# A change to a kernel

A Trainium2 kernel in raw Bass. Each change is traced through the code before it is run; then its result is given, and at the end why.

## The inputs

From the reference program:

~~~python
kernel_name = 'mk_early_fusion_d1_tok_img768_r4_aaea8b'
~~~

The reference program's inputs, by name, type and shape:

~~~text
x: float32 [8, 3, 96, 96]
txt: float32 [8, 128, 192]
L0_tok_proj_w: float32 [192, 768]
L0_tok_proj_b: float32 [192]
L0_tok_pos_embed: float32 [1, 36, 192]
L0_attn_e: float32 [2, 512, 192]
L0_attn_p: float32 [2, 512, 192]
L0_attn_ln_w: float32 [192]
L0_attn_W_qk: float32 [12, 192]
L0_attn_W_o: float32 [192, 2304]
L0_attn_wte: float32 [50257, 192]
L0_ffn_ln_w: float32 [192]
L0_ffn_w_router: float32 [192, 16]
L0_ffn_wi: float32 [16, 192, 768]
L0_ffn_wo: float32 [16, 768, 192]
~~~

## The kernel

This version passes the check below. Parts that the changes do not touch are left out, as marked.

~~~python
import numpy as np
import concourse.bass as bass
from concourse import mybir
# ... lines 4 to 9 stand in the diff
E0, E1 = 128, EMB - 128
HB = 3
NG = HEADS // HB
WCH = HEADS + HEADS // 2
# ... lines 14 to 18 left out
TOK = NBATCH * SEQ
MAXB = EXP + (TOK - EXP) // T
NSLOT = 4
VOCAB = 50257
WR = 14
# ... lines 24 to 29 stand in the diff
DIV = -(-(1 << 20) // T)
assert (TOK + T) * DIV < 1 << 24 and (TOK + T) * (DIV * T - (1 << 20)) < 1 << 20 and (MAXB + 1) % ZB == 0
D_X, D_BASE, D_RP, D_ROW, DW = 0, EMB, 2 * EMB, 2 * EMB + 1, 2 * EMB + 2
BIG = 1 << 20
C_ID, C_MA, C_MB, C_NA, C_NB, C_NBP = 0, 128, 256, 256 + SEQ, 257 + SEQ, 258 + SEQ
NCST = C_NBP + NBT
C_EM, C_ROW, C_BI = 0, EXP, EXP + SLOTS
C_MAT = C_BI + 1
PAIRS = [(i, b) for i in range(NBT) for b in range(NBATCH) if b * SB < (i + 1) * BP and (b + 1) * SB > i * BP]
M_TRI, M_BB, M_BX, M_BA = 0, 1, 4, 6
NMAT = M_BA + len(PAIRS)
NCST2 = C_MAT + NMAT * 128
NEG = -1e30
GROUPS = [(0, NBATCH - 1, 128), (NBATCH - 1, NBATCH, 128), (NBATCH, SLOTS - 1, BP), (SLOTS - 1, SLOTS, BP)]
def program(nc, patches, projw, projb, pos, txtA, txtB, txtBp, wqk, lnw, lnc, wte, wo_attn,
# ... lines 45 to 47 left out
    X = mybir.AxisListType.X
    ds = bass.ds
    xd = nc.dram_tensor("dispatched", (XROWS + 3 * T, DW), f32).ap()
    ctx = ExitStack()
    with ctx:
        def sb(name, shape, dt=f32):
# ... lines 54 to 56 left out
        def sem(name):
            return ctx.enter_context(nc.semaphore(name))
        cst = sb("cst", [128, NCST])
# ... lines 60 to 65 left out
        hB = sb("hB", [SB, NBATCH, EMB])
        wo_sb = sb("wo_sb", [128, WCH, EMB])
        ws = sb("ws", [128, 2, EMB])
# ... lines 69 to 71 left out
        rstd = sb("rstd", [128, 2, NBATCH])
        nmr = sb("nmr", [128, 2, NBATCH])
# ... lines 74 to 76 left out
        zT = sb("zT", [EC, 2, SEQ])
        w2 = sb("w2", [EC, 2, HEADS])
        Awf = sb("AwA", [128, 2 * HEADS * SA])
        AwA, AwB = Awf[0:EC, :].rearrange("p (k h s) -> p k h s", k=2, h=HEADS), sb("AwB", [EC, 2, HEADS, SB])
# ... lines 81 to 85 left out
        oTA, oTB = sb("oTA", [128, WCH, SA]), sb("oTB", [128, WCH, NBATCH * SB])
        wbuf = sb("wbuf", [128, WBUF * WR * EMB])
        wchunk = [wbuf[:, i * WR * EMB:(i + 1) * WR * EMB] for i in range(WBUF)]
        WIN, WON = 2 * FC * 128, FC * EMB
        wx = [sb(f"wx{q}", [128, WIN + WON]) for q in range(NSLOT)]
# ... lines 91 to 96 stand in the diff
        paf = PA[:, :, :].rearrange("p h s -> p (h s)")
        embT = paf[0:EC, 0:576].rearrange("p (k n) -> p k n", k=2)
        posb, pbb = cS[0:IMG, :], cN[0:IMG, :]
        st6 = sb("st6", [128, 2, NBATCH, 6])
        mv = sb("mv", [128, 2, NBATCH, 2])
# ... lines 102 to 104 left out
        mat32 = payf[:, 0:NMAT * 128]
# ... lines 106 to 130 left out
        avg = sb("avg", [128, 2])
        zeros = sb("zeros", [128, DW])
        ln96, one = sb("ln96", [EC, 2]), sb("one", [128, 1])
        mhalf = sb("mhalf", [128, 32])
        wsum = sb("wsum", [128, EMB])
        nwz = sb("nwz", [128, 2, NBATCH])
        bS = [pb("bS0"), pb("bS1")]
        bT = [pb("bT0"), pb("bT1")]
# ... lines 139 to 151 stand in the diff
        t_ready, t_used = sem("t_ready"), sem("t_used")
        o_ready, o_used, e_ready, e_used = (sem(n) for n in ("o_ready", "o_used", "e_ready", "e_used"))
        j_ready, j_used, jb_ready = sem("j_ready"), sem("j_used"), sem("jb_ready")
        acc_ready, avg_sum, avg_ready, c_ready, c_used = (sem(n) for n in ("acc_ready", "avg_sum", "avg_ready", "c_ready", "c_used"))
        tl_used, vl_ready, vz_ready = (sem(n) for n in ("tl_used", "vl_ready", "vz_ready"))
        rinv_ready, w2_ready = sem("rinv_ready"), sem("w2_ready")
        var_ready, pow_ready, basepar_ready, base_ready = (sem(n) for n in ("var_ready", "pow_ready", "basepar_ready", "base_ready"))
        norm_ready, nT_sum, nT_ready, lg_ready, le_ready, lx_ready = (sem(n) for n in
            ("norm_ready", "nT_sum", "nT_ready", "lg_ready", "le_ready", "lx_ready"))
        oh_ready, rank_ready, kp_ready, grank_ready, pos_ready, tab_ready = (sem(n) for n in
            ("oh_ready", "rank_ready", "kp_ready", "grank_ready", "pos_ready", "tab_ready"))
        jb_used, hc_ready = sem("jb_used"), sem("hc_ready")
        be_ready, be_row = sem("be_ready"), sem("be_row")
# ... lines 165 to 171 left out
        drop_ready, drop_out, pool_seq, ones_ready = (sem(n) for n in ("drop_ready", "drop_out", "pool_seq", "ones_ready"))
        even_stored, odd_stored = sem("even_stored"), sem("odd_stored")
        def is0(b):
            return isinstance(b, int) and b == 0
# ... lines 176 to 206 left out
        wv = wte[0:128 * WR * WCHUNKS, :].rearrange("(p c r) e -> p c (r e)", p=128, c=WCHUNKS)
        block = ctx.enter_context(nc.Block())
        SPR = 5
        TPB = 6
        LAST = NBATCH - 1
        BANK = (1, 0, 0, 1, 0)
        def t_before(b, q):
            if q == "z":
                return TPB * b + 3
# ... lines 216 to 238 stand in the diff
                sp.dma_start(wo_x[q], wo[ds(e, 1)].rearrange("x p c e -> (x p) c e")).then_inc(wox_in[q], 16)
            for q in range(NSLOT):
                weights(q, q)
            sp.wait_ge(scattered, 16 * SLOTS)
# ... lines 243 to 245 left out
            def block_loads(i, q, extra):
                b = i * XBUF + q
                if extra:
                    with sp.If(b + NSLOT < nb):
                        e = sp.value_load(beI[0:1, ds(b + NSLOT - EXP, 1)], min_val=0, max_val=EXP - 1)
                        sp.wait_ge(y_sum, b + 1)
# ... lines 252 to 274 left out
        def _(pool):
# ... lines 276 to 289 left out
            def rsqrt(y, x, k):
                pool.wait_ge(var_ready, k)
                nc.gpsimd.tensor_tensor(y, x, mhalf[0:y.shape[0], 0:x.shape[1] * x.shape[2]].rearrange("p (a b) -> p a b", a=2),
                                        ALU.pow).then_inc(pow_ready, 1)
            rsqrt(rstd[:, :, 0:2], nmr[:, :, 0:2], 1)
            def weigh(b, n, ks, gs=range(4)):
                pool.wait_ge(t_used, n)
                for g in gs:
                    hs, ss, dst = (slice(4 * g, 4 * g + 4), slice(0, SA), AwA) if g < 3 else (slice(0, HEADS), slice(SA, SEQ), AwB)
                    for k in ks:
                        o = dst[:, k, hs, :]
                        nc.gpsimd.tensor_tensor(o, zT[:, k, ss].unsqueeze(1).to_broadcast(list(o.shape)),
                                                w2[:, k, hs].unsqueeze(2).to_broadcast(list(o.shape)),
                                                ALU.mult).then_inc(aw_ready, 1)
            def add_wte(c, s, before):
                if is0(before):
                    pool.wait_ge(wte_first, 16 * WBUF)
                else:
                    pool.wait_ge(wte_in[s], 16 * before)
# ... lines 309 to 314 stand in the diff
                    if r < 3:
                        t, q = PA[:, 4 * r:4 * r + 4, :], rn[:, 4 * r:4 * r + 4]
                    else:
                        q0 = 2 * (r - 3)
# ... lines 319 to 334 stand in the diff
                        weigh(b + 1, t_before(b, "z") + 1, (0, 1), (2,))
                        normalise(b + 1, (0,))
# ... lines 337 to 348 stand in the diff
            nc.gpsimd.tensor_tensor(H[:, j0:j1, :], H[:, j0:j1, :], cN[:, :].unsqueeze(1).to_broadcast([128, j1 - j0, EMB]),
                                    ALU.add).then_inc(hc_ready, 1)
            for g, (j0, j1, n) in enumerate(GROUPS):
                rsqrt(rsq[0:n, :, j0:j1], var[0:n, :, j0:j1], 3 + g)
# ... lines 353 to 374 left out
            def block_step(i, q):
                pool.wait_ge(y_ready, i * XBUF + q + 1)
                pool.sem_inc(pool_seq, 1)
                to_out(ysb[q % 2], yrow[q % 2][:, 0:1], y_out[q % 2])
# ... lines 379 to 397 stand in the diff
                                     ACT.Copy).then_inc(t_used, 1)
            def values(b):
                act.wait_ge(z_ready, 2 * (b + 1))
                if not is0(b):
                    act.wait_ge(e_ready, 4 * b)
                for v, z, n in ((vA, zA, 128), (vB, zB, SB)):
                    nc.scalar.activation(v[0][0:n, 0:E0], z[0:n, 0:E0], ACT.Copy)
                    nc.scalar.activation(v[0][0:n, E0 + E1:E0 + 2 * E1], z[0:n, E0:EMB], ACT.Copy).then_inc(v_ready, 1)
            def exps(b, rounds):
                for r in rounds:
                    act.wait_ge(max_ready, SPR * b + r + 1)
                    bank = bS[r % 2]
                    if r < 3:
                        for j in range(4):
                            h = 4 * r + j
                            last = nc.scalar.activation(PA[:, h, :], bank[:, j * SA:(j + 1) * SA], ACT.Exp,
                                                        bias=negmax[:, h:h + 1], accum_out=lsum[:, h:h + 1])
                    else:
                        for j in range(2):
                            q = 2 * (r - 3) + j
                            last = nc.scalar.activation(PB[:, q, :], bank[0:HB * SB, j * SEQ:(j + 1) * SEQ], ACT.Exp,
                                                        bias=negmax[0:HB * SB, 12 + q:13 + q],
                                                        accum_out=lsum[0:HB * SB, 12 + q:13 + q])
                    last.then_inc(exp_ready, 1)
            def t_copy(b, q):
                act.wait_ge(t_ready, t_before(b, q) + 1)
                dst, src = pt_round(q, 0, bT[BANK[q]])
                nc.scalar.activation(dst, src, ACT.Copy).then_inc(t_used, 1)
            def o_copy(b, g):
                act.wait_ge(o_ready, 4 * b + g + 1)
# ... lines 428 to 439 stand in the diff
                t_copy(b, 2)
                o_copy(b, 1)
                o_copy(b, 2)
                if more:
                    exps(b + 1, (0,))
                t_copy(b, 3)
                t_copy(b, 4)
                if more:
                    exps(b + 1, (1,))
                o_copy(b, 3)
                if more:
# ... lines 451 to 456 stand in the diff
            act.wait_ge(late_in, 16 * 4)
            iteration(0)
            iteration(1)
            act.wait_ge(mat_in, 16)
            nc.scalar.activation(mat[:, :, :].rearrange("p m s -> p (m s)"), mat32, ACT.Copy).then_inc(mat_ready, 1)
# ... lines 462 to 464 left out
            def bases(g):
                act.wait_ge(basepar_ready, g + 1)
                j0, j1, n = GROUPS[g]
                for j in range(j0, j1):
                    nc.scalar.activation(base[0:n, j, :], H[0:n, j, :], ACT.Identity, bias=nmb[0:n, j:j + 1],
                                         scale=rsq1[0:n, j:j + 1]).then_inc(base_ready, 1)
# ... lines 471 to 520 left out
        def _(dve):
            chain = [0]
            def link(ins):
                chain[0] += 1
                ins.then_inc(dve_step, 1)
                dve.wait_ge(dve_step, chain[0])
            def newton(x, y, t):
                link(nc.vector.tensor_tensor(t, y, y, ALU.mult))
                link(nc.vector.tensor_tensor(t, t, x, ALU.mult))
                link(nc.vector.tensor_scalar(t, t, -0.5, 1.5, ALU.mult, ALU.add))
                link(nc.vector.tensor_tensor(y, y, t, ALU.mult))
            nc.vector.memset(ones[:], 1.0).then_inc(ones_ready, 1)
# ... lines 533 to 544 stand in the diff
                bank = (bT[0], bE, bJ, bO[1])[j]
                nc.vector.tensor_tensor(H[0:IMG, 2 * j:2 * j + 2, :],
# ... lines 547 to 561 stand in the diff
                x, y, t = nmr[:, :, b0:b1], rstd[:, :, b0:b1], nwz[:, :, b0:b1]
                dve.wait_ge(pow_ready, k)
                newton(x, y, t)
# ... lines 565 to 570 stand in the diff
                nc.vector.tensor_scalar(zA[:, :], H[:, ds(b, 1), :].rearrange("p b e -> p (b e)"), rstd[:, 0, ds(b, 1)],
                                        nmr[:, 0, ds(b, 1)], ALU.mult, ALU.add).then_inc(z_ready, 1)
                nc.vector.tensor_scalar(zB[0:SB, :], hB[:, ds(b, 1), :].rearrange("p b e -> p (b e)"), rstd[0:SB, 1, ds(b, 1)],
                                        nmr[0:SB, 1, ds(b, 1)], ALU.mult, ALU.add).then_inc(z_ready, 1)
            def row_max(b, r):
                dve.wait_ge(score_ready, SPR * b + r + 1)
                if r < 3:
                    nc.vector.tensor_reduce(negmax[:, 4 * r:4 * r + 4], bS[r % 2][:, :].rearrange("p (h s) -> p h s", h=4),
                                            X, ALU.max, negate=True).then_inc(max_ready, 1)
                else:
                    q = 12 + 2 * (r - 3)
                    nc.vector.tensor_reduce(negmax[0:HB * SB, q:q + 2], bS[r % 2][0:HB * SB, 0:2 * SEQ].rearrange("p (h s) -> p h s", h=2),
                                            X, ALU.max, negate=True).then_inc(max_ready, 1)
            def row_factor(b, r):
                dve.wait_ge(exp_ready, SPR * b + r + 1)
                n, q0, q1, c = (128, 4 * r, 4 * r + 4, C_NA) if r < 3 else (HB * SB, 6 + 2 * r, 8 + 2 * r, C_NB)
                nc.vector.reciprocal(rinv[0:n, q0:q1], lsum[0:n, q0:q1]).then_inc(rinv_ready, 1)
                dve.wait_ge(rinv_ready, SPR * b + r + 1)
                nc.vector.tensor_scalar(rn[0:n, q0:q1], rinv[0:n, q0:q1], cst[0:n, c:c + 1], None, ALU.mult).then_inc(rn_ready, 1)
            def t_low(b, q):
                dve.wait_ge(t_used, t_before(b, q) + 1)
                dst, src = pt_round(q, 1, bT[BANK[q]])
                nc.vector.tensor_tensor(dst, src, pt_round(q, 0, bT[0])[0], ALU.subtract).then_inc(tl_used, 1)
            def e_copy(b, g):
                dve.wait_ge(e_ready, 4 * b + g + 1)
                dst, src = e_round(b, g)
                nc.vector.tensor_scalar(dst, src, lncol[:, 1:2], None, ALU.mult).then_inc(e_used, 1)
            def value_low(b):
                dve.wait_ge(v_ready, 2 * (b + 1))
                for v, z, n in ((vA, zA, 128), (vB, zB, SB)):
                    nc.vector.tensor_tensor(v[1][0:n, 0:E0], z[0:n, 0:E0], v[0][0:n, 0:E0], ALU.subtract)
# ... lines 602 to 613 stand in the diff
                nc.vector.tensor_tensor(H[0:BP, j, :], JBANK[i][0:BP, 0:EMB], H[0:BP, j, :], ALU.add).then_inc(jb_used, 1)
                dve.wait_ge(jb_used, i + 1)
            def wte_total():
                dve.wait_ge(wte_added, 4)
                dve.wait_ge(wtail_in, 16)
                nc.vector.tensor_tensor(wsum[0:WTAIL, :], wsum[0:WTAIL, :], wtail[:, :], ALU.add).then_inc(acc_ready, 1)
            def residual(b):
                dve.wait_ge(j_ready, b + 1)
                row = H[:, ds(b, 1), :].rearrange("p b e -> p (b e)")
                nc.vector.tensor_tensor(row, bJ[:, 0:EMB], row, ALU.add).then_inc(j_used, 1)
            dve.wait_ge(vz_ready, 3)
# ... lines 625 to 645 stand in the diff
                row_max(b, 4)
# ... lines 647 to 660 stand in the diff
                e_copy(b, 0)
# ... lines 662 to 706 stand in the diff
                    dve.wait_ge(hc_ready, 1)
                elif j0 < NBATCH:
                    link(nc.vector.tensor_tensor(H[:, j0, :], H[:, j0, :], cN[:, :], ALU.add))
# ... lines 710 to 764 left out
            def place(B):
# ... lines 766 to 798 left out
                nc.vector.tensor_tensor(part(posI, B), part(drop, B), part(posF, B), ALU.add).then_inc(pos_ready, 1)
            t_low(LAST, 0)
            t_low(LAST, 1)
            b_rows(LAST)
            e_copy(LAST, 0)
# ... lines 804 to 812 stand in the diff
            e_copy(LAST, 3)
            norms(0)
            residual(LAST)
# ... lines 816 to 847 left out
            def block_step(i, q):
# ... lines 849 to 857 left out
                nc.vector.scalar_tensor_tensor(ysb[p], bE[0:T, 0:EMB], xb[q][:, D_RP:D_RP + 1], xb[q][:, D_BASE:D_BASE + EMB],
                                               ALU.mult, ALU.add).then_inc(y_ready, 1)
            for_blocks(dve, nb, block_step)
        @block.tensor
        def _(pe):
            SPLIT = ((0, 0), (1, 0), (0, 1))
            def mm(o, l, r, start=True, stop=True):
                return nc.tensor.matmul(o, l, r, start=start, stop=stop, skip_group_check=True)
            def stay_warm(bank, n):
                for _ in range(n):
                    mm(bank[:, :], ones[:, :], ones[:, :].unsqueeze(1).to_broadcast([128, 4, 128]))
# ... lines 869 to 886 stand in the diff
            def z_transpose(b, par):
                pe.wait_ge(z_ready, 2 * (b + 1))
                pe.wait_ge(cst_in, 16)
                for k in range(2):
                    nc.tensor.transpose(bT[par][0:EC, k * SEQ:k * SEQ + SA], zA[:, k * EC:(k + 1) * EC], ident)
                    last = nc.tensor.transpose(bT[par][0:EC, k * SEQ + SA:k * SEQ + SA + 128], zB[:, k * EC:(k + 1) * EC], ident)
                last.then_inc(t_ready, 1)
# ... lines 894 to 901 stand in the diff
                    pe.wait_ge(exp_ready, SPR * b + max(r - 1, 0))
                if r < 3:
                    mm(bank[:, :].rearrange("p (h s) -> p h s", h=4), idb[:, :], mask4, True, False)
# ... lines 905 to 914 left out
            def p_transpose(b, q):
                if q < 4:
                    pe.wait_ge(p_ready, SPR * b + (q + 1 if q < 3 else SPR))
                if q == 1:
                    pe.wait_ge(t_used, TPB * b + 1)
                elif q == 2:
                    pe.wait_ge(tl_used, 5 * b + 2)
                elif q == 3:
                    pe.wait_ge(t_used, t_before(b, 2))
                bank = bT[BANK[q]]
                if q < 3:
                    for j in range(4):
                        last = nc.tensor.transpose(bank[:, j * SA:(j + 1) * SA], PA[:, 4 * q + j, :], ident)
                else:
                    for g in range(NG):
                        if q == 3:
                            last = nc.tensor.transpose(bank[:, g * HS:(g + 1) * HS], PB[:, g, 0:SA], ident[0:HS, 0:HS])
                        else:
                            last = nc.tensor.transpose(bank[0:SB, g * HS:(g + 1) * HS], PB[:, g, SA:SEQ], ident[0:HS, 0:HS])
                last.then_inc(t_ready, 1)
            def value(b, g):
# ... lines 936 to 956 left out
                for odd in range(2):
                    part = slice(E0 + (1 - odd) * E1, E0 + (3 - odd) * E1)
                    for i, (x, y) in enumerate(SPLIT):
                        first, final = odd == 0 and i == 0, odd == 1 and i == 2
# ... lines 961 to 968 left out
            def project(b, c0, c1):
                if c0 == 0:
                    pe.wait_ge(wo_in, 16)
                    if not is0(b):
                        pe.wait_ge(j_used, b)
                    pe.wait_ge(o_used, 4 * b + 3)
                    pe.wait_ge(e_used, 4 * b + 3)
                for c in range(c0, c1):
                    last = mm(bJ[:, 0:EMB], oTA[:, c, :], wo_sb[:, c, :], c == 0, c == WCH - 1)
                if c1 == WCH:
                    last.then_inc(j_ready, 1)
            def b_scores(b):
# ... lines 981 to 1008 stand in the diff
                    done = 4 * (NBATCH if i == 2 else LAST - 1)
                    pe.wait_ge(o_used, done)
                    pe.wait_ge(e_used, done)
                    if i < 2:
                        pe.wait_ge(j_used, LAST - 1)
# ... lines 1014 to 1017 left out
                if c1 == WCH:
                    last.then_inc(jb_ready, 1)
            def iteration(b, final=False):
                start(b)
                if final:
# ... lines 1023 to 1029 stand in the diff
                p_transpose(b, 2)
                value(b, 1)
# ... lines 1032 to 1039 stand in the diff
                if final:
                    pe.wait_ge(jb_used, 2)
                project(b, 0, 4)
                p_transpose(b, 4)
                score(b + 1, 1)
# ... lines 1045 to 1077 stand in the diff
                pe.wait_ge(nT_ready, done)
                for j in range(j0, j1):
                    n, c = (BP, NBATCH * 128 + (j - NBATCH) * BP) if j >= NBATCH else (128, j * 128)
                    for k in range(2):
                        last = mm(bE[0:n, j * EXP:(j + 1) * EXP], nT[:, k, c:c + n], wr_sb[:, k, :], k == 0, k == 1)
# ... lines 1083 to 1203 left out
def kernel(**inputs):
# ... lines 1205 to 1212 left out
    txt, cut = a["txt"], SA - IMG
# ... lines 1214 to 1217 left out
    cst, cst2 = constants()
# ... lines 1219 to 1238 left out
~~~

## The check

Each version is built for the chip and then run in the instruction-level simulator with its race detector on. The run must end, and the outputs must be finite and agree with the reference within bounds. A version can fail by a data race, a semaphore race, a deadlock, NaN or inf, wrong values, a read of memory that it has not written, or a refusal by the build. The simulator fills memory that was never written with NaN and refuses most reads of bytes that still belong to an earlier tile.

## Change 1, to the kernel above

~~~diff
--- before.py
+++ after.py
@@ -4,6 +4,7 @@
 from contextlib import ExitStack
 NBATCH, SEQ, EMB, HEADS = 8, 164, 192, 12
 IMG = 36
+EF = 2 * IMG
 SA = 128
 SB = SEQ - SA
 EC = 96
@@ -24,6 +25,7 @@
 WCHUNKS = VOCAB // 128 // WR
 WTAIL = VOCAB - 128 * WR * WCHUNKS
 WBUF = 2
+WPLAIN = 6
 XBUF = NSLOT
 XROWS = (MAXB + 1) * T
 ZB = 4
@@ -91,6 +93,10 @@
         wi_sb = [w[0:EC, 0:WIN].rearrange("p (k c m) -> p k c m", k=2, c=FC) for w in wx]
         wo_x = [w[:, WIN:WIN + WON].rearrange("p (c e) -> p c e", c=FC) for w in wx]
         wtail = sb("wtail", [WTAIL, EMB])
+        plain = wx[0][:, :]
+        psums = wx[1][:, 0:WPLAIN * EMB]
+        HALF, WSC = WR // 2 * EMB, EMB // (NBATCH - 2)
+        wfold = wx[1][:, WPLAIN * EMB:(WPLAIN + 1) * EMB]
         cS, cN = sb("cS", [128, EMB]), sb("cN", [128, EMB])
         pat_sb = Awf[:, 0:6 * 288].rearrange("p (k n) -> p k n", k=6)
         pw_sb = Awf[:, 1728:1728 + 6 * EMB].rearrange("p (k e) -> p k e", k=6)
@@ -139,13 +145,15 @@
         bO = [pb("bO0"), pb("bO1")]
         bE = pb("bE")
         bJ = pb("bJ")
-        cst_in, cst2_in, mat_in, pat_in, txt_in, small_in, late_in, wo_in = (sem(n) for n in
-            ("cst_in", "cst2_in", "mat_in", "pat_in", "txt_in", "small_in", "late_in", "wo_in"))
+        cst_in, cst2_in, mat_in, pat_in, txt_in, hb_in, pos_in, w_in, late_in, wo_in = (sem(n) for n in
+            ("cst_in", "cst2_in", "mat_in", "pat_in", "txt_in", "hb_in", "pos_in", "w_in", "late_in", "wo_in"))
         wte_in = [sem(f"wte_in{i}") for i in range(WBUF)]
         wte_first = sem("wte_first")
+        plain_in, plain_used = sem("plain_in"), sem("plain_used")
         wtail_in, wte_added, dve_step, pool_step = (sem(n) for n in ("wtail_in", "wte_added", "dve_step", "pool_step"))
         emb_ready, embT_ready, tok_ready, tok_added = (sem(n) for n in ("emb_ready", "embT_ready", "tok_ready", "tok_added"))
-        z_ready, v_ready, aw_ready, aw0_ready = sem("z_ready"), sem("v_ready"), sem("aw_ready"), sem("aw0_ready")
+        z_ready, v_ready, aw_ready, aw0_ready, awB0_ready = (sem(n) for n in ("z_ready", "v_ready", "aw_ready", "aw0_ready", "awB0_ready"))
+        fold_ready, ws_ready = sem("fold_ready"), sem("ws_ready")
         bf_ready, mat_ready = sem("bf_ready"), sem("mat_ready")
         score_ready, max_ready, exp_ready, rn_ready, p_ready = (sem(n) for n in
             ("score_ready", "max_ready", "exp_ready", "rn_ready", "p_ready"))
@@ -216,23 +224,30 @@
             return TPB * b + 1 + q + (q >= 2 and not (isinstance(b, int) and b == LAST))
         @block.sync
         def _(sp):
+            def plain_loads(sp):
+                for n in range(WPLAIN):
+                    if n:
+                        sp.wait_ge(plain_used, 4 * n)
+                    sp.dma_start(plain, wv[:, WCHUNKS - WPLAIN + n, :]).then_inc(plain_in, 16)
             sp.dma_start(pw_sb, projw).then_inc(pat_in, 16)
             sp.dma_start(pat_sb, patches).then_inc(pat_in, 16)
             sp.dma_start(H[IMG:128, 0:NBATCH, :], txtA).then_inc(txt_in, 16)
-            sp.wait_ge(small_in, 16 * 4)
             sp.wait_ge(cst_in, 16)
-            sp.wait_ge(txt_in, 32)
+            sp.wait_ge(hb_in, 16)
+            sp.wait_ge(pos_in, 32)
+            sp.wait_ge(txt_in, 16)
             sp.dma_start(wo_sb[:, :, :], wo_attn).then_inc(wo_in, 16)
             for s in range(WBUF):
                 sp.dma_start(wchunk[s], wv[:, s, :]).then_inc(wte_first, 16)
             sp.dma_start(H[0:BP, NBATCH:SLOTS, :], txtBp).then_inc(late_in, 16)
             sp.dma_start(cst2[:], cst2_d[:, 0:C_MAT]).then_inc(cst2_in, 16)
             sp.dma_start(wtail[:], wte[VOCAB - WTAIL:VOCAB, :]).then_inc(wtail_in, 16)
+            sp.dma_start(mat32, cst2_d[:, C_MAT:NCST2]).then_inc(mat_in, 16)
+            plain_loads(sp)
             sp.wait_ge(zero_ready, 1)
             for n in range(XROWS // (ZB * T)):
                 sp.dma_start(xd[n * ZB * T:(n + 1) * ZB * T, :].rearrange("(p n) e -> p n e", n=ZB),
                              zeros[0:T, :].unsqueeze(1).to_broadcast([T, ZB, DW])).then_inc(zero_done, 16)
-            sp.dma_start(mat32, cst2_d[:, C_MAT:NCST2]).then_inc(mat_in, 16)
             sp.wait_ge(acc_ready, 1)
             def weights(e, q):
                 sp.dma_start(wi_sb[q], wi[ds(e, 1)].rearrange("x p k c m -> (x p) k c m")).then_inc(wi_in[q], 16)
@@ -309,6 +324,17 @@
                     pool.sem_inc(pool_seq, 1)
                 pool.dma_start(wchunk[s], wv[:, ds(c, 1), :].rearrange("p c x -> p (c x)"), accum_op=ALU.add,
                                max_dma_last_dim=WR * EMB * 4 // 2).then_inc(wte_in[s], 16)
+            def add_wte_nth(i, r):
+                add_wte(6 * i + r + WBUF, r % 2, 3 * i + r // 2)
+            def fold_slots():
+                for k in range(WBUF):
+                    pool.wait_ge(wte_in[k], 16 * ((WCHUNKS - WPLAIN) // WBUF - 1))
+                pool.sem_inc(pool_seq, 1)
+                pool.dma_start(wchunk[0], wchunk[1], accum_op=ALU.add, max_dma_last_dim=WR * EMB * 4 // 2).then_inc(fold_ready, 16)
+            def fold_rows():
+                pool.wait_ge(fold_ready, 16)
+                pool.sem_inc(pool_seq, 1)
+                pool.dma_start(wchunk[0][:, 0:HALF], wchunk[0][:, HALF:2 * HALF], accum_op=ALU.add).then_inc(fold_ready, 16)
             def normalise(b, rounds=range(SPR)):
                 for r in rounds:
                     pool.wait_ge(rn_ready, SPR * b + r + 1)
@@ -319,16 +345,19 @@
                         t, q = PB[:, q0:q0 + 2, :], rn[0:HB * SB, 12 + q0:14 + q0]
                     nc.gpsimd.tensor_tensor(t, t, q.unsqueeze(2).to_broadcast(list(t.shape)), ALU.mult).then_inc(p_ready, 1)
             pool.wait_ge(w2_ready, 1)
-            weigh(0, 1, (1,))
+            weigh(0, 1, (1,), range(3))
+            rsqrt(rstd[:, :, 2:NBATCH], nmr[:, :, 2:NBATCH], 2)
+            weigh(0, 1, (1,), (3,))
+            normalise(0, range(1))
             add_wte(2, 0, 0)
+            normalise(0, range(1, 2))
             add_wte(3, 1, 0)
-            normalise(0, range(3))
-            rsqrt(rstd[:, :, 2:NBATCH], nmr[:, :, 2:NBATCH], 2)
-            def iteration(b, more):
+            normalise(0, range(2, 3))
+            def iteration(b, i, r):
                 normalise(b, range(3, SPR))
                 for k in range(4):
-                    if more:
-                        add_wte(4 * b + 4 + k, k % 2, 2 * b + 1 + k // 2)
+                    if r is not None and k < 3:
+                        add_wte_nth(i, r + k)
                     if k == 0:
                         weigh(b + 1, t_before(b, "z") + 1, (0, 1), (0, 1))
                     elif k == 1:
@@ -337,12 +366,16 @@
                     elif k == 2:
                         normalise(b + 1, (1,))
                         weigh(b + 1, t_before(b, "z") + 1, (0, 1), (3,))
+                        if r is None:
+                            fold_slots()
                     else:
                         normalise(b + 1, (2,))
-            with pool.Fori(0, NBATCH - 2) as b:
-                iteration(b, True)
-            iteration(NBATCH - 2, False)
+            with pool.Fori(0, (NBATCH - 2) // 2) as i:
+                iteration(2 * i, i, 2)
+                iteration(2 * i + 1, i, 5)
+            iteration(NBATCH - 2, 0, None)
             normalise(LAST, range(3, SPR))
+            fold_rows()
             j0, j1, n = GROUPS[0]
             pool.wait_ge(c_used, 1)
             pool.wait_ge(j_used, LAST)
@@ -379,19 +412,24 @@
             for_blocks(pool, nb, block_step)
         @block.scalar
         def _(act):
-            for dst, src in ((posb, pos), (pbb, projb), (w2[:], wqk), (ln96[:], lnw)):
-                act.dma_start(dst, src).then_inc(small_in, 16)
             act.dma_start(cst[:], cst_d).then_inc(cst_in, 16)
-            act.dma_start(hB[:], txtB).then_inc(txt_in, 16)
+            act.dma_start(hB[:], txtB).then_inc(hb_in, 16)
+            for dst, src in ((posb, pos), (pbb, projb)):
+                act.dma_start(dst, src).then_inc(pos_in, 16)
+            for dst, src in ((w2[:], wqk), (ln96[:], lnw)):
+                act.dma_start(dst, src).then_inc(w_in, 16)
             for dst, src in ((lncol[:], lnc), (flnb[:], flnw), (wr_sb[:], wrt)):
                 act.dma_start(dst, src).then_inc(late_in, 16)
             act.wait_ge(cst_in, 16)
             nc.scalar.activation(idb[:], ident, ACT.Copy).then_inc(bf_ready, 1)
             nc.scalar.activation(maskA[:], cst[:, C_MA:C_MA + SA], ACT.Copy).then_inc(bf_ready, 1)
             nc.scalar.activation(maskB[:], cst[:, C_MB:C_MB + SEQ], ACT.Copy).then_inc(bf_ready, 1)
+            act.wait_ge(emb_ready, 1)
+            nc.scalar.activation(embT[:, :, 0:EF], bT[1][0:EC, 0:256].rearrange("p (k n) -> p k n", k=2)[:, :, 0:EF],
+                                 ACT.Copy).then_inc(embT_ready, 1)
             for k in range(2):
-                act.wait_ge(emb_ready, k + 1)
-                nc.scalar.activation(embT[:, k, :], bO[k][0:EC, 0:NBATCH * IMG], ACT.Copy).then_inc(embT_ready, 1)
+                act.wait_ge(emb_ready, k + 2)
+                nc.scalar.activation(embT[:, k, EF:NBATCH * IMG], bO[k][0:EC, EF:NBATCH * IMG], ACT.Copy).then_inc(embT_ready, 1)
             def zt_copy(n, par):
                 act.wait_ge(t_ready, n)
                 nc.scalar.activation(zT[:, :, :], bT[par][0:EC, 0:2 * SEQ].rearrange("p (k s) -> p k s", k=2),
@@ -428,12 +466,9 @@
                 dst, src = o_round(b, g)
                 nc.scalar.activation(dst, src, ACT.Copy, scale=lncol[:, 0:1]).then_inc(o_used, 1)
             def iteration(b, more=True):
-                if is0(b):
-                    exps(b, range(3, SPR))
                 t_copy(b, 0)
                 t_copy(b, 1)
-                if not is0(b):
-                    exps(b, range(3, SPR))
+                exps(b, range(3, SPR))
                 if more:
                     zt_copy(t_before(b, "z") + 1, 1)
                 o_copy(b, 0)
@@ -451,6 +486,12 @@
                     values(b + 1)
                     exps(b + 1, (2,))
             zt_copy(1, 0)
+            act.wait_ge(w2_ready, 1)
+            act.wait_ge(t_used, 1)
+            for h in range(HEADS):
+                last = nc.scalar.activation(AwA[:, 0, h, :], zT[:, 0, 0:SA], ACT.Copy, scale=w2[:, 0, h:h + 1])
+                if h % 4 == 3:
+                    last.then_inc(aw0_ready, 1)
             act.wait_ge(vz_ready, 9)
             values(0)
             exps(0, range(3))
@@ -533,12 +574,6 @@
             nc.vector.memset(one[:], 1.0)
             nc.vector.memset(oneX[:], 1.0)
             link(nc.vector.memset(mv[:, :, :, :].rearrange("p a b c -> p (a b c)"), 1.0))
-            dve.wait_ge(small_in, 16 * 4)
-            link(nc.vector.tensor_tensor(posb, posb, pbb, ALU.add))
-            link(nc.vector.tensor_tensor(w2[:, :, :], w2[:, :, :], ln96[:, :].unsqueeze(2).to_broadcast([EC, 2, HEADS]), ALU.mult))
-            link(nc.vector.tensor_tensor(w2[:, :, :], w2[:, :, :], w2[:, :, :], ALU.mult))
-            nc.vector.tensor_scalar(w2[:, :, :], w2[:, :, :], float(EMB) ** -0.5, None, ALU.mult).then_inc(w2_ready, 1)
-            dve.wait_ge(txt_in, 32)
             eps = 1e-5
             def add_patches(j):
                 dve.wait_ge(tok_ready, j + 1)
@@ -547,15 +582,24 @@
                                         bank[0:IMG, 0:2 * EMB].rearrange("p (b e) -> p b e", b=2),
                                         posb.unsqueeze(1).to_broadcast([IMG, 2, EMB]), ALU.add).then_inc(tok_added, 1)
                 dve.wait_ge(tok_added, j + 1)
+            dve.wait_ge(hb_in, 16)
             for b in range(NBATCH):
-                nc.vector.bn_stats(st6[0:SB, 1, b, :], hB[:, b, :])
+                last = nc.vector.bn_stats(st6[0:SB, 1, b, :], hB[:, b, :])
+            link(last)
+            for b in range(NBATCH):
+                nc.vector.bn_aggr(mv[0:SB, 1, b, :], st6[0:SB, 1, b, :])
+            dve.wait_ge(pos_in, 16 * 2)
+            link(nc.vector.tensor_tensor(posb, posb, pbb, ALU.add))
+            dve.wait_ge(w_in, 16 * 2)
+            link(nc.vector.tensor_tensor(w2[:, :, :], w2[:, :, :], ln96[:, :].unsqueeze(2).to_broadcast([EC, 2, HEADS]), ALU.mult))
+            link(nc.vector.tensor_tensor(w2[:, :, :], w2[:, :, :], w2[:, :, :], ALU.mult))
+            nc.vector.tensor_scalar(w2[:, :, :], w2[:, :, :], float(EMB) ** -0.5, None, ALU.mult).then_inc(w2_ready, 1)
             def variances(b0, b1):
                 for b in range(b0, b1):
                     last = nc.vector.bn_stats(st6[:, 0, b, :], H[:, b, :])
                 link(last)
                 for b in range(b0, b1):
-                    nc.vector.bn_aggr(mv[:, 0, b, :], st6[:, 0, b, :])
-                    last = nc.vector.bn_aggr(mv[0:SB, 1, b, :], st6[0:SB, 1, b, :])
+                    last = nc.vector.bn_aggr(mv[:, 0, b, :], st6[:, 0, b, :])
                 link(last)
                 nc.vector.tensor_scalar(nmr[:, :, b0:b1], mv[:, :, b0:b1, 1], 1.0 + eps, eps * eps, ALU.mult, ALU.add).then_inc(var_ready, 1)
             def factors(b0, b1, k):
@@ -565,6 +609,7 @@
                 link(nc.vector.tensor_scalar(x, mv[:, :, b0:b1, 0], -1.0, None, ALU.mult))
                 link(nc.vector.tensor_tensor(x, x, y, ALU.mult))
             add_patches(0)
+            dve.wait_ge(txt_in, 16)
             variances(0, 2)
             factors(0, 2, 1)
             def z(b):
@@ -602,12 +647,25 @@
                     part = slice(E0 + E1, E0 + 2 * E1)
                     nc.vector.tensor_tensor(v[1][0:n, part], z[0:n, E0:EMB], v[0][0:n, part], ALU.subtract).then_inc(vl_ready, 1)
                 dve.wait_ge(vl_ready, 2 * (b + 1))
-            def wte_sum(k):
-                for s in range(WBUF):
-                    dve.wait_ge(wte_in[s], 16 * (WCHUNKS // WBUF - 1))
+            def plain_sum(b, k):
+                dve.wait_ge(plain_in, 16 * (b + 1))
                 q = slice(k * EMB // 4, (k + 1) * EMB // 4)
-                nc.vector.tensor_reduce(wsum[:, q], wbuf[:, :].rearrange("p (r e) -> p e r", e=EMB)[:, q, :], X,
-                                        ALU.add).then_inc(wte_added, 1)
+                nc.vector.tensor_reduce(psums.rearrange("p (n e) -> p n e", e=EMB)[:, ds(b, 1), q].rearrange("p n e -> p (n e)"),
+                                        plain.rearrange("p (r e) -> p e r", e=EMB)[:, q, :], X, ALU.add).then_inc(plain_used, 1)
+            def wo_sum(i):
+                c = ds(i * WSC, WSC)
+                nc.vector.tensor_reduce(ws[:, 0, c], wo_sb[:, 0:HEADS, c].rearrange("p h e -> p e h"), X, ALU.add)
+                nc.vector.tensor_reduce(ws[:, 1, c], wo_sb[:, HEADS:WCH, c].rearrange("p h e -> p e h"), X, ALU.add).then_inc(ws_ready, 1)
+            def wte_total():
+                dve.wait_ge(plain_used, 4 * WPLAIN)
+                nc.vector.tensor_reduce(wsum[:, :], psums.rearrange("p (n e) -> p e n", e=EMB), X, ALU.add).then_inc(wte_added, 1)
+                dve.wait_ge(fold_ready, 32)
+                nc.vector.tensor_reduce(wfold[:, :], wbuf[:, 0:HALF].rearrange("p (r e) -> p e r", e=EMB), X, ALU.add).then_inc(wte_added, 1)
+                dve.wait_ge(wte_added, 2)
+                dve.wait_ge(wtail_in, 16)
+                nc.vector.tensor_tensor(wsum[:, :], wsum[:, :], wfold[:, :], ALU.add).then_inc(wte_added, 1)
+                dve.wait_ge(wte_added, 3)
+                nc.vector.tensor_tensor(wsum[0:WTAIL, :], wsum[0:WTAIL, :], wtail[:, :], ALU.add).then_inc(acc_ready, 1)
             def residual_b(i):
                 dve.wait_ge(jb_ready, i + 1)
                 j = NBATCH + i
@@ -625,21 +683,20 @@
             z(0)
             for j in range(1, 4):
                 add_patches(j)
+            variances(2, NBATCH)
+            row_max(0, 0)
             dve.wait_ge(t_used, 1)
-            for g in range(4):
-                hs, ss, dst = (slice(4 * g, 4 * g + 4), slice(0, SA), AwA) if g < 3 else (slice(0, HEADS), slice(SA, SEQ), AwB)
-                o = dst[:, 0, hs, :]
-                nc.vector.tensor_tensor(o, zT[:, 0, ss].unsqueeze(1).to_broadcast(list(o.shape)),
-                                        w2[:, 0, hs].unsqueeze(2).to_broadcast(list(o.shape)), ALU.mult).then_inc(aw0_ready, 1)
-            row_max(0, 0)
+            nc.vector.tensor_tensor(AwB[:, 0, :, :], zT[:, 0, SA:SEQ].unsqueeze(1).to_broadcast([EC, HEADS, SB]),
+                                    w2[:, 0, :].unsqueeze(2).to_broadcast([EC, HEADS, SB]), ALU.mult).then_inc(awB0_ready, 1)
             row_max(0, 1)
             row_factor(0, 0)
+            value_low(0)
+            row_factor(0, 1)
             row_max(0, 2)
-            row_factor(0, 1)
-            row_factor(0, 2)
-            value_low(0)
             dve.wait_ge(t_ready, 1)
             z(1)
+            row_factor(0, 2)
+            factors(2, NBATCH, 2)
             dve.wait_ge(late_in, 16 * 4)
             def b_rows(b):
                 row_max(b, 3)
@@ -647,14 +704,9 @@
                 row_factor(b, 3)
                 row_factor(b, 4)
             def iteration(b, more):
-                if is0(b):
-                    b_rows(b)
                 t_low(b, 0)
                 t_low(b, 1)
-                if is0(b):
-                    variances(2, NBATCH)
-                else:
-                    b_rows(b)
+                b_rows(b)
                 if not more:
                     dve.wait_ge(late_in, 64)
                     residual_b(0)
@@ -662,45 +714,45 @@
                 t_low(b, 2)
                 e_copy(b, 1)
                 e_copy(b, 2)
-                if not more:
-                    wte_sum(0)
-                    wte_sum(1)
-                if is0(b):
-                    factors(2, NBATCH, 2)
+                if more:
+                    plain_sum(b, 0)
                 row_max(b + 1, 0)
-                if not more:
+                if more:
+                    plain_sum(b, 1)
+                else:
                     residual_b(1)
                 t_low(b, 3)
                 row_factor(b + 1, 0)
                 t_low(b, 4)
                 row_max(b + 1, 1)
+                if more:
+                    plain_sum(b, 2)
                 e_copy(b, 3)
                 row_factor(b + 1, 1)
-                if not more:
-                    wte_sum(2)
-                    wte_sum(3)
-                    wte_total()
                 value_low(b + 1)
                 if more:
                     dve.wait_ge(t_ready, t_before(b, "z") + 1)
                     z(b + 2)
                 row_max(b + 1, 2)
+                if more:
+                    plain_sum(b, 3)
                 row_factor(b + 1, 2)
-                if not more:
-                    dve.wait_ge(avg_sum, 1)
-                    nc.vector.tensor_scalar(avg[:, :], bE[:, 0:2], 1.0 / VOCAB, None, ALU.mult).then_inc(avg_ready, 1)
-                    dve.wait_ge(c_ready, 1)
-                    nc.vector.tensor_copy(cS[:, :], bE[:, 0:EMB])
-                    nc.vector.tensor_scalar(cN[:, :], bE[:, 0:EMB], cst[:, C_NA:C_NA + 1], -1.0, ALU.mult, ALU.mult).then_inc(c_used, 1)
-                    dve.wait_ge(c_used, 1)
+                if not is0(b):
+                    wo_sum(b - 1)
                 residual(b)
             iteration(0, True)
             dve.wait_ge(wo_in, 16)
-            nc.vector.tensor_reduce(ws[:, 0, :], wo_sb[:, 0:HEADS, :].rearrange("p h e -> p e h"), X, ALU.add)
-            nc.vector.tensor_reduce(ws[:, 1, :], wo_sb[:, HEADS:WCH, :].rearrange("p h e -> p e h"), X, ALU.add)
             with dve.Fori(1, NBATCH - 2) as b:
                 iteration(b, True)
             iteration(NBATCH - 2, False)
+            def mean():
+                dve.wait_ge(avg_sum, 1)
+                nc.vector.tensor_scalar(avg[:, :], bS[0][:, 0:2], 1.0 / VOCAB, None, ALU.mult).then_inc(avg_ready, 1)
+            def mean_rows():
+                dve.wait_ge(c_ready, 1)
+                nc.vector.tensor_copy(cS[:, :], bS[1][:, 0:EMB])
+                nc.vector.tensor_scalar(cN[:, :], bS[1][:, 0:EMB], cst[:, C_NA:C_NA + 1], -1.0, ALU.mult, ALU.mult).then_inc(c_used, 1)
+                dve.wait_ge(c_used, 1)
             def stats(g):
                 j0, j1, n = GROUPS[g]
                 if g == 0:
@@ -804,9 +856,12 @@
             t_low(LAST, 2)
             e_copy(LAST, 1)
             e_copy(LAST, 2)
+            wte_total()
+            t_low(LAST, 3)
+            mean()
+            t_low(LAST, 4)
+            mean_rows()
             stats(0)
-            t_low(LAST, 3)
-            t_low(LAST, 4)
             dve.wait_ge(cst2_in, 16)
             dve.wait_ge(mat_ready, 1)
             nc.vector.tensor_copy(pay[:, :, D_ROW], cst2[:, C_ROW:C_ROW + SLOTS])
@@ -869,18 +924,26 @@
             pe.wait_ge(ones_ready, 1)
             stay_warm(bS[0], 14)
             pe.wait_ge(pat_in, 32)
-            for k2 in range(2):
+            def embed(o, k2, n0, n1):
                 for k in range(6):
-                    last = mm(bO[k2][0:EC, 0:NBATCH * IMG], pw_sb[:, k, k2 * EC:(k2 + 1) * EC], pat_sb[:, k, :], k == 0, k == 5)
-                last.then_inc(emb_ready, 1)
-            pe.wait_ge(cst_in, 16)
-            pe.wait_ge(embT_ready, 2)
-            for j in range(4):
+                    last = mm(o, pw_sb[:, k, k2 * EC:(k2 + 1) * EC], pat_sb[:, k, n0:n1], k == 0, k == 5)
+                return last
+            def token_transpose(j):
                 bank = (bT[0], bE, bJ, bO[1])[j]
                 for c in range(4):
                     b, k = 2 * j + c // 2, c % 2
                     last = nc.tensor.transpose(bank[0:IMG, c * EC:(c + 1) * EC], embT[:, k, b * IMG:(b + 1) * IMG], ident[0:EC, 0:EC])
                 last.then_inc(tok_ready, 1)
+            embed(bT[1][0:EC, 0:EF], 0, 0, EF)
+            embed(bT[1][0:EC, 128:128 + EF], 1, 0, EF).then_inc(emb_ready, 1)
+            embed(bO[0][0:EC, EF:NBATCH * IMG], 0, EF, NBATCH * IMG).then_inc(emb_ready, 1)
+            pe.wait_ge(cst_in, 16)
+            pe.wait_ge(embT_ready, 1)
+            token_transpose(0)
+            embed(bO[1][0:EC, EF:NBATCH * IMG], 1, EF, NBATCH * IMG).then_inc(emb_ready, 1)
+            pe.wait_ge(embT_ready, 3)
+            for j in range(1, 4):
+                token_transpose(j)
             HS = HB * SB
             mask4 = maskA[:, :].unsqueeze(1).to_broadcast([128, 4, SA])
             mask2 = maskB[0:HS, :].unsqueeze(1).to_broadcast([HS, 2, SEQ])
@@ -894,8 +957,10 @@
             def score(b, r, first=False):
                 bank = bS[r % 2]
                 if is0(b):
-                    pe.wait_ge(aw0_ready, min(r + 1, 4))
+                    pe.wait_ge(aw0_ready, min(r + 1, 3))
                     pe.wait_ge(aw_ready, min(r + 1, 4))
+                    if r >= 3:
+                        pe.wait_ge(awB0_ready, 1)
                 else:
                     pe.wait_ge(aw_ready, 8 * b - 4 + min(2 * r + 2, 8))
                 if not first:
@@ -981,28 +1046,31 @@
                 score(b, 3)
                 score(b, 4)
             def start(b):
+                p_transpose(b, 0)
                 if is0(b):
+                    score(b, 3)
+                    p_transpose(b, 1)
+                    score(b, 4)
+                else:
+                    p_transpose(b, 1)
                     b_scores(b)
-                p_transpose(b, 0)
-                p_transpose(b, 1)
-                if not is0(b):
-                    b_scores(b)
-            stay_warm(bS[0], 16)
+            stay_warm(bS[0], 6)
             z_transpose(0, 0)
-            stay_warm(bS[0], 8)
+            stay_warm(bS[0], 6)
             pe.wait_ge(bf_ready, 3)
             for r in range(3):
                 score(0, r, r < 2)
             def wte_mean():
                 pe.wait_ge(acc_ready, 1)
-                pe.wait_ge(e_used, 4 * LAST)
-                mm(bE[:, 0:1], wsum[:, 0:E0], one[:, :])
-                mm(bE[0:E1, 1:2], wsum[:, E0:EMB], one[:, :])
-                mm(bE[E1:128, 1:2], wsum[:, E0:EMB], one[:, :]).then_inc(avg_sum, 1)
+                pe.wait_ge(exp_ready, SPR * NBATCH)
+                mm(bS[0][:, 0:1], wsum[:, 0:E0], one[:, :])
+                mm(bS[0][0:E1, 1:2], wsum[:, E0:EMB], one[:, :])
+                mm(bS[0][E1:128, 1:2], wsum[:, E0:EMB], one[:, :]).then_inc(avg_sum, 1)
             def mean_projected():
                 pe.wait_ge(avg_ready, 1)
+                pe.wait_ge(ws_ready, NBATCH - 2)
                 for k in range(2):
-                    last = mm(bE[:, 0:EMB], avg[:, k:k + 1].to_broadcast([128, 128]), ws[:, k, :], k == 0, k == 1)
+                    last = mm(bS[1][:, 0:EMB], avg[:, k:k + 1].to_broadcast([128, 128]), ws[:, k, :], k == 0, k == 1)
                 last.then_inc(c_ready, 1)
             def project_b(i, c0=0, c1=WCH):
                 if c0 == 0:
@@ -1023,7 +1091,6 @@
                     project_b(0)
                 if is0(b):
                     pe.wait_ge(tok_added, 4)
-                    stay_warm(bJ, 12)
                 pe.wait_ge(tl_used, 5 * b + 1)
                 z_transpose(b + 1, 1)
                 value(b, 0)
@@ -1032,8 +1099,6 @@
                 value(b, 2)
                 if final:
                     project_b(1)
-                if is0(b):
-                    stay_warm(bJ, 14)
                 pe.wait_ge(t_used, t_before(b, "z") + 1)
                 score(b + 1, 0)
                 p_transpose(b, 3)
@@ -1045,33 +1110,23 @@
                 value(b, 3)
                 project(b, 4, 10)
                 score(b + 1, 2)
-                if final:
-                    project(b, 10, 12)
-                    pe.wait_ge(exp_ready, SPR * (b + 1) + 2)
-                    stay_warm(bS[1], 5)
-                    wte_mean()
-                    project(b, 12, 16)
-                    stay_warm(bS[1], 8)
-                    mean_projected()
-                    project(b, 16, WCH)
-                else:
-                    project(b, 10, WCH)
+                project(b, 10, WCH)
             iteration(0)
             with pe.Fori(1, LAST - 1) as b:
                 iteration(b)
             iteration(LAST - 1, True)
             start(LAST)
-            pe.wait_ge(c_used, 1)
             value(LAST, 0)
             p_transpose(LAST, 2)
             value(LAST, 1)
             value(LAST, 2)
             p_transpose(LAST, 3)
-            pe.wait_ge(exp_ready, SPR * NBATCH)
-            stay_warm(bS[1], 5)
             project(LAST, 0, 4)
+            wte_mean()
             p_transpose(LAST, 4)
-            project(LAST, 4, 9)
+            project(LAST, 4, 8)
+            mean_projected()
+            project(LAST, 8, 9)
             value(LAST, 3)
             project(LAST, 9, WCH)
             def logits(j0, j1, done):
~~~

### Trace

1. Hunks in order.
- Constants: `EF = 72`, `WPLAIN = 6`.
- Buffers: `plain` on `wx[0]`, `psums` and `wfold` on `wx[1]`, `HALF`, `WSC`.
- Semaphores: `small_in` and part of `txt_in` split into `hb_in`, `pos_in`, `w_in`; new `plain_in`, `plain_used`, `awB0_ready`, `fold_ready`, `ws_ready`.
- SP: `plain_loads`, and the `mat32` load moved forward.
- Pool: `add_wte_nth`, `fold_slots`, `fold_rows`, a new prologue order, a loop of two iterations per trip.
- ACT: load order, `embT` in three copies, `AwA` k=0 built there, `exps` after `t_copy`.
- DVE prologue: early statistics of `hB`, then `w2`.
- DVE helpers: `wte_sum` removed; `plain_sum`, `wo_sum` and a `wte_total` added ahead of `residual_b`.
- DVE body: `AwB` k=0, `plain_sum` calls, `mean`, `mean_rows`, and `wte_total()` in the LAST part.
- PE: split `embed`, new `start(0)`, the mean in `bS[0]`/`bS[1]` instead of `bE`.

2. Sizes and chunk counts. `WCHUNKS = 50257 // 128 // 14 = 28` and `WTAIL = 81`. Chunks 0 and 1 are loaded plainly and 2 and 3 are added first. `add_wte_nth` takes chunk `6*i + r + 2` for r = 2..7: i=0 gives 4..9, i=1 gives 10..15, i=2 gives 16..21. Each slot gets ten adds, and `fold_slots` waits `16 * ((28 - 6) // 2 - 1) = 160`. The `before` values for slot 0 run 1, 2, 3, then 4 at i=1, matching one prologue add plus three per trip. Plain loads cover 22..27. The counts agree.

3. Can SP's plain loads stall the others? SP waits `plain_used` 4, 8, .. 20 between loads. DVE calls `plain_sum` four times for each b = 0..5, so 24 increments in all. Load n+1 is issued only after sum n, hence one transfer in flight on `plain_in`. ACT needs `mat_in` after its `iteration(1)`, and that load now precedes `plain_loads`. No cycle forms here.

4. Do the early embeddings overrun a bank or an alias? PE puts both first pieces in `bT[1]` and increments `emb_ready` on the second; ACT waits 1. The `bO[0]` and `bO[1]` pieces give 2 and 3, which ACT waits as `k + 2`. `token_transpose(0)` needs only columns 0..71 and waits `embT_ready` 1; the others wait 3. `pat_sb` and `pw_sb` share `Awf` with `AwA`, yet ACT reaches its `AwA` writes only after `emb_ready` 3, and Pool reaches its own only after `t_used` 1, behind that wait. PE matmuls complete in program order, as the Trainium skill's TensorE page states, so the inputs are finished with.

5. Weights for b=0. ACT increments `aw0_ready` three times (h = 3, 7, 11), and `score` waits `min(r + 1, 3)`. Pool gives `aw_ready` 3 before its wait for `var_ready` 2, and the fourth after it. DVE reaches `variances(2, NBATCH)` before any score is awaited. `AwB` k=0 is closed by `pe.wait_ge(awB0_ready, 1)` for r >= 3. The next `zt_copy` waits for a PE transpose issued after those waits, so `zT` is not overwritten early.

6. First iteration order. PE issues p0, `score(0,3)`, p1, `score(0,4)`; ACT copies p0 and p1 and then does `exps` 3 and 4; DVE does `t_low` 0 and 1 before `b_rows`. `score(0,4)` needs `exp_ready` 3, already produced by `exps(0, range(3))`. The order progresses.

7. The reduction of wo. `wo_sum(b - 1)` runs for b = 1..6, i = 0..5, with 32 columns each, covering 192 and giving `ws_ready` 6 = `NBATCH - 2`. Closed.

8. Who makes `acc_ready`, and through which function body? The new helper is inserted after `wo_sum`: it increments `wte_added` once for `wsum`, once for `wfold`, and once for their sum, waiting 2 and 3. Is the old helper gone? The hunk's old range is `-602,12`, that is lines 602 to 613, and the only lines it deletes are those of `wte_sum`. The next DVE hunk starts at old line 625. Lines 614 to 624 are therefore kept: the tail of `residual_b` (2), then `def wte_total():` with `dve.wait_ge(wte_added, 4)` and its following lines (4), `residual` (4), and `dve.wait_ge(vz_ready, 3)` (1). That makes 11 lines, exactly 614 to 624. The offsets confirm it: 602 maps to 647, the hunk grows by 13, and 625 maps to 683, a difference of 58 = 45 + 13.

9. So the Python scope has two definitions of `wte_total`, the new one first and the old one second. The call `wte_total()` stands after `e_copy(LAST, 2)`, when the name is bound to the second. The new body is never traced. The emitted instructions are `dve.wait_ge(wte_added, 4)`, `dve.wait_ge(wtail_in, 16)` and the tail add.

10. Who increments `wte_added` now? In the old code the four `wte_sum(k)` calls did; the helper and all its calls are deleted. The other increments stand in the shadowed new body, which emits nothing. `plain_sum` increments `plain_used`, the folds `fold_ready`, `wo_sum` `ws_ready`. Left-out lines are unchanged, and the printed old sums already account for the 4. The semaphore stays at 0 and the wait for 4 cannot be met.

11. What follows. DVE stops before `t_low(LAST, 3)`. `acc_ready` never rises, so PE stops in `wte_mean` at `pe.wait_ge(acc_ready, 1)` and SP stops at its own wait for `acc_ready`. Pool waits for `c_used`. No engine can release DVE.

12. Remaining places. `fold_rows` follows `normalise(LAST, ...)`, fed by `b_rows(LAST)` ahead of the stop; its DMA waits `fold_ready` 16. The mean's banks `bS[0]` and `bS[1]` are guarded by `exp_ready` 40. The `plain_sum` output view merges a size-1 axis with a 48-wide slice; whether the builder takes that is not shown, though the axis adds no elements. `wx[0]` and `wx[1]` are reloaded only after `acc_ready`.

13. Weighing. No earlier fault was found in the loops or the prologue. The unmet wait on `wte_added` is certain on every schedule. The forecast is a hang on DVE in the last batch, with a small chance that a refused view comes first.

Verdict before the run: it deadlocks (chance of passing: 3 in 100).

### Result

The version deadlocked.

~~~text
DeadlockException: Deadlock detected!
simulate(): machine quiescent with 17 timeline(s) still parked — deadlock:
  core 0 I-1138: parked on SemWait { wait: SyncWait { sync_type: semaphore, id: 137, ant_name: Some("t_ready"), wait_mode: sem_ge_imm, wait_value: Some(48), wait_reg: None }, receive_overhead_ns: 8 }
  core 0 I-1844: parked on SemWait { wait: SyncWait { sync_type: semaphore, id: 116, ant_name: Some("wte_added"), wait_mode: sem_ge_imm, wait_value: Some(4), wait_reg: None }, receive_overhead_ns: 11 }
  core 0 I-3101: parked on SemWait { wait: SyncWait { sync_type: semaphore, id: 146, ant_name: Some("acc_ready"), wait_mode: sem_ge_imm, wait_value: Some(1), wait_reg: None }, receive_overhead_ns: 12 }
[cut]
~~~

## Trying a fix

Steps 8 to 10 found this fault: I-1844 is the wait of the old `wte_total` for `wte_added` at 4, never incremented. I-3101 waits for `acc_ready` behind it, as step 11 says. The repair must let the call reach the new body, so the later definition goes.

~~~diff
--- before.py
+++ after.py
@@ -672,8 +672,4 @@
                 nc.vector.tensor_tensor(H[0:BP, j, :], JBANK[i][0:BP, 0:EMB], H[0:BP, j, :], ALU.add).then_inc(jb_used, 1)
                 dve.wait_ge(jb_used, i + 1)
-            def wte_total():
-                dve.wait_ge(wte_added, 4)
-                dve.wait_ge(wtail_in, 16)
-                nc.vector.tensor_tensor(wsum[0:WTAIL, :], wsum[0:WTAIL, :], wtail[:, :], ALU.add).then_inc(acc_ready, 1)
             def residual(b):
                 dve.wait_ge(j_ready, b + 1)
~~~

With one definition left, DVE waits for 24 on `plain_used` and 32 on `fold_ready`, both supplied before or beside it, and its own `wte_added` counts reach 3. `acc_ready` then rises and PE, SP and Pool proceed. The new sums, `mean` and `mean_rows` run for the first time, so a race or wrong value hidden by the hang may show. `wfold` and `psums` are disjoint and read before `wx` is reloaded, so passing is likely. Chance of passing: 88 in 100.

The patched version passed the check.

The run confirms that with one definition left the build, the race detector and the values all pass; the patched version was not run on a chip. The patch cures the fault and gives up no overlap and no part of the change. The sums in the new `wte_total`, `mean` and `mean_rows` ran for the first time, and no second fault showed; `plain_sum` and `wo_sum` had already been emitted ahead of the stop. No other doubled helper appears in the printed lines. No hunk was tested alone.

## Why change 1 failed

Python binds a name to the last `def` executed before the call, so a rewritten helper placed ahead of the old one emits nothing when every call comes after both. A semaphore wait is met only by increments that are emitted. Before the change, `wte_sum(0)` to `wte_sum(3)` supplied the four that the old body waits for. A chip would hang as well: the Trainium skill's page on debugging hangs names an unsatisfiable semaphore wait as a usual cause (not run).

The trace in hindsight. The forecast of a deadlock was right for the right cause; steps 8 to 10 decided it and hold. Step 12's doubt about the `plain_sum` view is settled: the build accepted it, since the simulator ran, and the patched version passed. Step 13's finding of no earlier fault in the loops or the prologue also agrees with that pass.

To carry over. When a helper is rewritten at a new place, check that no old definition of the same name is executed between the new one and the call: the last `def` before the call decides which waits are emitted, and the increments that those waits count must still be emitted.
